# A change to a kernel

A Trainium2 kernel in raw Bass. Each change is traced through the code before it is run; then its result is given, and at the end why.

## The inputs

The reference program's inputs, by name, type and shape:

~~~text
x: float32 [16, 224, 512]
ctx_768: float32 [16, 750, 384]
L0_xattn_Wq: float32 [512, 512]
L0_xattn_bq: float32 [512]
L0_xattn_Wk: float32 [512, 384]
L0_xattn_bk: float32 [512]
L0_xattn_Wv: float32 [512, 384]
L0_xattn_bv: float32 [512]
L0_xattn_Wo: float32 [512, 512]
L0_xattn_bo: float32 [512]
L0_ffn_w1: float32 [8, 512, 256]
L0_ffn_b1: float32 [8, 256]
L0_ffn_w2: float32 [8, 256, 512]
L0_ffn_b2: float32 [8, 512]
L0_ffn_centroids: float32 [8, 512]
L0_ffn_w_route: float32 [8, 512]
~~~

## The kernel

This version passes the check below. Parts that the changes do not touch are left out, as marked.

~~~python
from contextlib import ExitStack
import concourse.bass as bass
from concourse import mybir
F32 = mybir.dt.float32
F32R = mybir.dt.float32r
ALU = mybir.AluOpType
ACT = mybir.ActivationFunctionType
AX = mybir.AxisListType
P = 128
B, NQ, D = 16, 224, 512
NKV, C = 750, 384
H, HD = 16, 32
SCALE = 1.0 / float(HD) ** 0.5
EPS = 1e-5
DC, CC = D // P, C // P
QT, QP = 2, NQ // 2
KT, KP = 6, NKV // 6
# ... lines 18 to 23 left out
I32 = mybir.dt.int32
RSQRT_SEED = float(0x5F3759DF)
RSQRT_STEPS = 12
SCRATCH = {}
def rsqrt(dve, done, before, src, eps, guard, v, y, tmp, first=0, last=RSQRT_STEPS):
# ... lines 29 to 31 left out
    for _ in range(3):
# ... lines 33 to 42 left out
def wait_all(eng, *waits):
    counts = [n if isinstance(n, int) else eng.snap(eng.to_reg(n)) for _, n in waits]
    for (semaphore, _), n in zip(waits, counts):
# ... lines 46 to 52 left out
PROLOGUE = (["xT0", "xT1"] + [k + s for s in ("_0", "_1") for k in ("K0", "K1", "Q")]
# ... lines 54 to 59 left out
        if kind[0] in "xV" or (t >= 2 and kind in ("K0", "K1", "Q")) or (t == 3 and kind == "mT"):
            return False
    return True
def unit_table():
# ... lines 64 to 68 left out
    base = {"prologue": 0, "first": len(PROLOGUE)}
# ... lines 70 to 81 left out
def attention_phase(nc, x, ctxT, wqT, bq, wkT, bk, wvT, bv, woT, bo, ident, x1):
    with ExitStack() as es:
        def sb(name, shape, dt=F32):
            return es.enter_context(nc.sbuf_tensor(name, shape, dt))
        def sem(name):
            return es.enter_context(nc.semaphore(name))
# ... lines 88 to 94 left out
        ones = sb("ones", [P, HD])
# ... lines 96 to 108 left out
        psum_p = sb("psum_p", [P, GH, NQ])
        mx, mneg = sb("mx", [P, 2 * GH]), sb("mneg", [2 * GH, QP], F32R)
        o_s, rec = sb("o_s", [P, NQ]), sb("rec", [P, NQ])
        oT_h, oT_l = sb("oT_h", [P, NG, NQ], F32R), sb("oT_l", [P, NG, NQ], F32R)
        S = es.enter_context(nc.psum_tensor("S", [P, 3, 512], F32))
        X = es.enter_context(nc.psum_tensor("X", [P, 2, 512], F32))
        O = es.enter_context(nc.psum_tensor("O", [P, 512], F32))
        M = es.enter_context(nc.psum_tensor("M", [P, 2, 512], F32))
        w_in = [sem(f"w_in_{n}") for n in "kqvo"]
        c_in = sem("c_in")
        cleared = sem("cleared")
        w_hi, w_lo = sem("w_hi"), sem("w_lo")
# ... lines 121 to 133 left out
        m_in = sem("m_in")
        x_full, max_done = sem("x_full"), sem("max_done")
        s_full, exp_done = sem("s_full"), sem("exp_done")
        pv_done = sem("pv_done")
        sum_step = sem("sum_step")
        ocopy_done, on_done = sem("ocopy_done"), sem("on_done")
        oh_done, ol_done = sem("oh_done"), sem("ol_done")
        xv = x.rearrange("(b t p) d -> b p t d", t=QT, p=QP)
        SCRATCH["acc"] = nc.dram_tensor("acc", (B * NQ + P, D), F32, kind="Internal").ap()
        x1v = x1.rearrange("(b t p) d -> b p t d", t=QT, p=QP)
        accv = SCRATCH["acc"][0:B * NQ, :].rearrange("(b t p) d -> b p t d", t=QT, p=QP)
        ctxv = ctxT.rearrange("b (c p) n -> b c p n", p=P)
        raw_k = pr[:].rearrange("p a b c n -> p (a b c n)")[:, 0:CC * D]
        raw_q = pr[:].rearrange("p a b c n -> p (a b c n)")[:, CC * D:CC * D + DC * D]
        raw_v = v01[:].rearrange("p a n -> p (a n)")
        raw_o = v23[:].rearrange("p a b n -> p (a b n)")[:, 0:DC * D]
        def v_of(t, par):
# ... lines 151 to 153 left out
        def batches(eng, one):
            one(0, "first", 0)
            with eng.Fori(0, (B - 2) // 2) as pair:
                one(pair * 2 + 1, "mid", 1)
                one(pair * 2 + 2, "mid", 0)
            one(B - 1, "last", 1)
        def has(part, t, kind):
            return (t, kind) in PARTS[part]
        def wait_full(eng, part, b, t, kind):
            bank, count = misc(part, b, t, kind)
            eng.wait_ge(misc_full[bank], count + 1)
            return bank
        def wait_freed(eng, part, b, t, *kinds):
            for semaphore, count in freed(part, b, t, *kinds):
                eng.wait_ge(semaphore, count)
        def freed(part, b, t, *kinds):
            last = dict(misc(part, b, t, kind) for kind in kinds)
            return [(misc_free[bank], count + 1) for bank, count in last.items()]
# ... lines 172 to 175 left out
        with nc.Block() as block:
            @block.sync
            def _(sp):
                def load_w(n, dst, src):
                    sp.dma_start(dst.rearrange("p (c n) -> p c n", n=D),
                                 src.rearrange("(c p) n -> p c n", p=P)).then_inc(w_in[n], 16)
# ... lines 182 to 185 left out
                def stack_q(t):
                    for row, src in ((0, qh_s), (HD, qh_s), (2 * HD, ql_s)):
                        sp.dma_start(qst[row:row + HD, GH * t:GH * (t + 1), :].bitcast(F32),
                                     src[:, :].bitcast(F32)).then_inc(qst_in, 16)
                def stack_k(t):
                    for row, src in ((0, kh_s), (2 * HD, kh_s), (HD, kl_s)):
                        sp.dma_start(kst[row:row + HD, GH * t:GH * (t + 1), :].bitcast(F32),
                                     src[:, :].bitcast(F32)).then_inc(kst_in, 16)
# ... lines 194 to 200 left out
                for dst, src in ((id_s[:, :], ident), (bk_s[:, :], bk), (bq_s[:, :], bq), (bv_s[:, :], bv),
                                 (bo_s[:, :], bo.partition_broadcast(P))):
                    sp.dma_start(dst, src).then_inc(c_in, 16)
# ... lines 204 to 250 left out
                sp.wait_ge(x1_out, 32 * (B - 1))
                load_x(B - 1)
                wait_freed(sp, "epilogue", 0, 0, "O0", "O1")
                sp.dma_start(x1v[B - 1], xb[0:QP, :, :]).then_inc(x1_out, 16)
                sp.dma_start(accv[B - 1], xb[0:QP, :, :]).then_inc(x1_out, 16)
                sp.wait_ge(x1_out, 32 * B)
            @block.gpsimd
            def _(pool):
                def ctx_lo_part(b, c):
                    pool.wait_ge(ctx_hi, CC * b + c + 1)
                    pool.tensor_tensor(out=ctx_l[:, c, :], in0=ctx_r[:, c % 2, :], in1=ctx_h[:, c, :],
                                       op=ALU.subtract).then_inc(ctx_lo, 1)
                def add_chunk(g, p, buf):
                    pool.wait_ge(exp_done, 12 * g + 4 * p + 4)
                    tiles = [pr[0:KP, buf, :, i, :] for i in range(2)]
                    if p == 0:
                        pool.tensor_tensor(out=psum_p[0:KP, :, :], in0=tiles[0], in1=tiles[1],
                                           op=ALU.add).then_inc(sum_step, 1)
                        return
                    for i in range(2):
                        pool.wait_ge(sum_step, 5 * g + 2 * p - 1 + i)
                        pool.tensor_tensor(out=psum_p[0:KP, :, :], in0=psum_p[0:KP, :, :], in1=tiles[i],
                                           op=ALU.add).then_inc(sum_step, 1)
                def add_bo():
                    for qt in range(QT):
                        pool.tensor_tensor(out=xb[0:QP, qt, :], in0=xb[0:QP, qt, :], in1=bo_s[0:QP, :],
                                           op=ALU.add).then_inc(bo_added, 1)
# ... lines 278 to 301 left out
                pool.wait_ge(x_in, 16 * 2 * B)
                add_bo()
            @block.scalar
            def _(act):
                def w_split(dst, raw, scale, n):
                    act.wait_ge(w_in[n], 16)
                    act.activation(dst[:, :, :], raw.rearrange("p (c n) -> p c n", n=D), ACT.Copy,
                                   scale=scale).then_inc(w_hi, 1)
# ... lines 310 to 317 left out
                def k_hi(part, b, t, kind, g, tg, i):
                    off, w = KHALF[i]
                    bank = wait_full(act, part, b, t, kind)
                    act.activation(kh_s[:, off:off + w], M[:, bank, 0:w], ACT.Identity,
                                   bias=bk_s[:, tg:tg + 1]).then_inc(kh_done, 1)
                def q_hi(part, b, t, kind, g, tg):
                    bank = wait_full(act, part, b, t, kind)
                    act.activation(qh_s[:, :], M[:, bank, 0:NQ], ACT.Identity,
                                   bias=bq_s[:, tg:tg + 1]).then_inc(qh_done, 1)
                def max_out(part, b, t):
                    bank, _ = misc(part, b, t, "mT")
# ... lines 329 to 444 left out
            def _(dve):
# ... lines 446 to 470 left out
                def xT_rest(part, b, t, i, n):
                    bank, _ = misc(part, b, t, f"xT{i}")
# ... lines 473 to 477 left out
                def k_lo(part, b, t, kind, g, tg, i):
                    off, w = KHALF[i]
                    bank, _ = misc(part, b, t, kind)
# ... lines 481 to 484 left out
                def q_lo(part, b, t, kind, g, tg):
                    bank, _ = misc(part, b, t, kind)
# ... lines 487 to 515 left out
                def normalise(part, b, t, g):
                    bank, count = misc(part, b, t, "den")
# ... lines 518 to 600 left out
            def _(pe):
                def claim(part, b, t, kind):
                    bank, count = misc(part, b, t, kind)
# ... lines 604 to 648 left out
                def transpose_max(part, b, t, g):
                    bank, full = claim(part, b, t, "mT")
                    pe.wait_ge(max_done, 8 * (g + 1))
                    pe.transpose(M[0:2 * GH, bank, 0:QP], mx[0:QP, :], id_s[0:QP, 0:QP]).then_inc(full, 1)
# ... lines 653 to 656 left out
                pe.wait_ge(w_lo, 1)
                for g in range(2):
                    project_k("prologue", 0, 0, f"K0_{g}", g, 0)
                    project_k("prologue", 0, 0, f"K1_{g}", g, 1)
                    if g == 0:
                        pe.wait_ge(w_lo, 2)
# ... lines 663 to 665 left out
                pe.wait_ge(w_lo, 3)
# ... lines 667 to 672 left out
                pe.wait_ge(w_lo, 4)
# ... lines 674 to 782 left out
                values(4 * B - 1, NG - 1, 1, 2)
                denominators("epilogue", 0, 0, 4 * B - 1)
                for qt in range(QT):
                    project_o("epilogue", 0, 0, qt, B)
E, DE = 8, 256
FT = E * DE // P
TB = 512
NM = TB // P
# ... lines 791 to 804 stand in the diff
            return es.enter_context(nc.sbuf_tensor(name, shape, dt))
        def sem(name):
            return es.enter_context(nc.semaphore(name))
        acc = SCRATCH["acc"]
        xn_d = nc.dram_tensor("xn_d", (DUMP + P, ROW), F32, kind="Internal").ap()
        w1_h, w1_l = sb("w1_h", [P, E, DC, DE], F32R), sb("w1_l", [P, E, DC, DE], F32R)
        w2_h, w2_l = sb("w2_h", [P, E, 2, D], F32R), sb("w2_l", [P, E, 2, D], F32R)
        b1_s, b1_hl = sb("b1_s", [P, 2 * E]), sb("b1_hl", [P, E, DE], F32R)
        b1_th, b1_tl = sb("b1_th", [2 * E, P], F32R), sb("b1_tl", [2 * E, P], F32R)
        rows = sb("rows", [P, 2, NM, ROW])
        xTf = sb("xTf", [P, DC, TB])
        stage = sb("stage", [P, 2, 2 * D])
        id_s = sb("id2_s", [P, P])
# ... lines 818 to 825 stand in the diff
        vrec, settled = sb("bvrec", [P, NM]), sb("bsettled", [P, 1])
# ... lines 827 to 837 stand in the diff
        table_i, empty = sb("table_i", [P, SLOTS], I32), sb("empty", [P, SLOTS])
        xg = sb("xg", [P, XG, ROW])
        xTs = sb("xTs", [P, 2, 2, DC, P], F32R)
        hid = sb("hid", [P, 2, DE])
        hTs = sb("hTs", [P, 2, 2, 2, P], F32R)
# ... lines 843 to 851 stand in the diff
        Y = es.enter_context(nc.psum_tensor("Y", [P, 2, 512], F32))
        fold = [Y[:, 0, :], Y[:, 1, :], M[:, 0, :], M[:, 1, :]]
        c_in, b1_in, b2_in = sem("c_in"), sem("b1_in"), sem("b2_in")
        made, cleared, masks = sem("made"), sem("ecleared"), sem("masks")
        b1_full, b1_hi, b1_lo, b1_both = sem("b1_full"), sem("b1_hi"), sem("b1_lo"), sem("b1_both")
        dump_out = sem("dump_out")
        cent_ss, newton_c, cent_done = sem("cent_ss"), sem("newton_c"), sem("cent_done")
        rw_full, rw_done = sem("rw_full"), sem("rw_done")
        w_in = [sem("ew_in0"), sem("ew_in1")]
        w_hi, w_lo = sem("ew_hi"), sem("ew_lo")
# ... lines 862 to 866 left out
        route, gap_exp = sem("route"), sem("gap_exp")
        place, sums_full = sem("place"), sem("sums_full")
        hot, hot_used = sem("hot"), sem("hot_used")
        table_done, which_done = sem("table_done"), sem("which_done")
        g_in = [sem(f"g_in{n}") for n in range(XG)]
        gate_read = sem("gate_read")
        t_full, xh_done, xl_done = sem("t_full"), sem("xh_done"), sem("xl_done")
# ... lines 874 to 880 stand in the diff
        pieces = []
        for e in range(E):
            for i, (w, hi, lo, n) in enumerate(((w1, w1_h, w1_l, DE), (w2, w2_h, w2_l, D))):
                raw = stage[:, i, :].rearrange("p (c n) -> p c n", n=n)
                pieces.append((w[e].rearrange("(c p) n -> p c n", p=P), hi[:, e], lo[:, e], raw))
        with nc.Block() as block:
            @block.sync
# ... lines 888 to 906 stand in the diff
                sp.wait_ge(b1_hi, 1)
                sp.dma_start(b1_hl[0:1, :, :].bitcast(F32), b1_th[:, :].bitcast(F32)).then_inc(b1_both, 16)
                sp.wait_ge(b1_lo, 1)
                sp.dma_start(b1_hl[1:2, :, :].bitcast(F32), b1_tl[:, :].bitcast(F32)).then_inc(b1_both, 16)
# ... lines 911 to 925 stand in the diff
            @block.gpsimd
            def _(pool):
                pool.memset(xg[:, 0, :], 0.0).then_inc(cleared, 1)
                pool.memset(b1_hl[:, :, :].bitcast(F32), 0.0).then_inc(cleared, 1)
                pool.memset(ones[:, :], 1.0).then_inc(made, 1)
                pool.memset(ones_r[:, :].bitcast(F32), 1.0).then_inc(made, 1)
                pool.iota(iota[:, :], [[1, P]], base=0, channel_multiplier=0,
                          allow_small_or_imprecise_dtypes=True).then_inc(made, 1)
                pool.iota(lane[:, :], [[1, 1]], base=DUMP + 1, channel_multiplier=1,
                          allow_small_or_imprecise_dtypes=True).then_inc(made, 1)
                pool.iota(token[:, :], [[P, NT]], base=1, channel_multiplier=1,
# ... lines 937 to 946 stand in the diff
                        pool.wait_ge(gate_read, i - XG + 1)
                    pool.indirect_dma_start(out=xg[:, i % XG, :], out_offset=None, in_=xn_d[:, :],
                                            in_offset=bass.IndirectOffsetOnAxis(ap=table_i[:, i:i + 1], axis=0)
                                            ).then_inc(g_in[i % XG], 16)
                pool.wait_ge(row_out[0], 16 * 4)
                pool.wait_ge(row_out[1], 16 * 3)
                pool.wait_ge(dump_out, 32)
                pool.wait_ge(table_done, 1)
# ... lines 955 to 969 stand in the diff
                    _, hi, _, raw = pieces[n]
# ... lines 971 to 977 stand in the diff
                act.activation(rw[:, :, :], HT[:, 0, 0:2 * E * DC].rearrange("p (c e) -> p c e", e=2 * E),
                               ACT.Copy).then_inc(rw_done, 1)
                for k in range(NB):
                    for c in range(DC):
                        act.wait_ge(fold_full, DC * k + c + 1)
                        if c == 0 and k:
                            act.wait_ge(lg_full, k)
                        act.activation(xTf[:, c, :], fold[c], ACT.Copy).then_inc(fold_out, 1)
                    w_part(2 * k)
                    act.wait_ge(route, ROUTE_STEPS * k + GAP_STEP)
                    act.activation(gap[:, :], gap[:, :], ACT.Exp).then_inc(gap_exp, 1)
                    w_part(2 * k + 1)
                for n in range(2 * NB, W_PIECES):
                    w_part(n)
                def x_high(i):
# ... lines 993 to 995 left out
                    act.activation(xTs[:, 0, i % 2, :, :], M[:, i % 2, :].rearrange("p (c n) -> p c n", n=P),
# ... lines 997 to 1002 left out
                def h_high(i):
                    act.wait_ge(ht_full, i + 1)
                    if i >= 2:
                        act.wait_ge(y_full, i - 1)
                    act.activation(hTs[:, 0, i % 2, :, :], HT[:, i % 2, 0:DE].rearrange("p (c n) -> p c n", n=P),
                                   ACT.Copy).then_inc(hh_done, 1)
# ... lines 1009 to 1017 stand in the diff
                x_high(1)
                gelu(0)
                h_high(0)
                for i in range(TILES):
                    if i + 2 < TILES:
                        x_high(i + 2)
                    if i + 1 < TILES:
                        gelu(i + 1)
                        h_high(i + 1)
                    y_scale(i)
            @block.vector
            def _(dve):
                def over_e(ap):
                    return ap.broadcast_to([P, NM, E])
                dve.wait_ge(made, 6)
                dve.tensor_scalar(upper[:, :], iota[:, :], float(DUMP + 1), lane[:, 0:1], ALU.add,
                                  ALU.is_gt).then_inc(masks, 1)
                dve.wait_ge(cent_ss, 1)
                rsqrt(dve, newton_c, 0, css[:, :], NORM_EPS2, ALU.max, cve[:, :], cinv[:, :], ctmp[:, :])
                dve.tensor_scalar(rc[0:E, :], rc[0:E, :], cinv[:, 0:1], None, ALU.mult).then_inc(cent_done, 1)
                dve.wait_ge(b1_hi, 1)
                dve.tensor_tensor(out=b1_tl[:, :], in0=HT[0:2 * E, 1, 0:P], in1=b1_th[:, :],
                                  op=ALU.subtract).then_inc(b1_lo, 1)
                def normalise(k):
                    x = rows[:, k % 2, :, :]
                    r = rs[:, k % 2, :]
                    n = LN_STEPS * k
                    dve.wait_ge(x_in[k % 2], 16 * (k // 2 + 1))
                    for m in range(NM):
                        dve.bn_stats(stats[:, m, :], x[:, m, 0:D]).then_inc(ln_stat, 1)
# ... lines 1048 to 1052 left out
                    dve.tensor_scalar(ve[:, 0:NM], mv[:, :, 1], EPS, None, ALU.add).then_inc(newton, 1)
                    dve.wait_ge(newton, n + 1)
                    dve.reciprocal(vrec[:, :], ve[:, 0:NM]).then_inc(newton, 1)
                    dve.wait_ge(newton, n + 2)
                    dve.scalar_tensor_tensor(out=ve[:, NM:2 * NM], in0=mv[:, :, 1], scalar=float(D), in1=vrec[:, :],
                                             op0=ALU.mult, op1=ALU.mult).then_inc(newton, 1)
# ... lines 1059 to 1061 left out
                    dve.tensor_scalar(r.bitcast(I32), ve[:, :].bitcast(I32), 1, None,
                                      ALU.logical_shift_right).then_inc(newton, 1)
                    dve.wait_ge(newton, n + 5)
                    dve.tensor_scalar(r.bitcast(I32), r.bitcast(I32), -1.0, RSQRT_SEED, ALU.mult,
                                      ALU.add).then_inc(newton, 1)
                    for i in range(3):
                        dve.wait_ge(newton, n + 6 + 3 * i)
                        dve.tensor_tensor(out=rtmp[:, :], in0=r, in1=r, op=ALU.mult).then_inc(newton, 1)
                        dve.wait_ge(newton, n + 7 + 3 * i)
                        dve.scalar_tensor_tensor(out=rtmp[:, :], in0=rtmp[:, :], scalar=-0.5, in1=ve[:, :],
                                                 op0=ALU.mult, op1=ALU.mult).then_inc(newton, 1)
                        dve.wait_ge(newton, n + 8 + 3 * i)
                        dve.scalar_tensor_tensor(out=r, in0=rtmp[:, :], scalar=1.5, in1=r, op0=ALU.add,
                                                 op1=ALU.mult).then_inc(newton, 1)
                    dve.wait_ge(newton, n + LN_STEPS)
                    for m in range(NM):
                        dve.tensor_scalar(x[:, m, 0:D], x[:, m, 0:D], mv[:, m, 0:1], r[:, m:m + 1], ALU.subtract,
                                          ALU.mult).then_inc(xn_done, 1)
                def choose(k):
                    n = ROUTE_STEPS * k
# ... lines 1082 to 1088 stand in the diff
                    dve.wait_ge(route, n + 1)
                    dve.tensor_tensor(out=logit[:, :, :], in0=logit[:, :, :], in1=lg[:, :, E:2 * E],
                                      op=ALU.add).then_inc(route, 1)
                    dve.wait_ge(route, n + 2)
                    dve.tensor_copy(settled[:, :], id_s[:, 0:1])
                    for m in range(NM):
                        dve.max(top8[:, m, :], logit[:, m, :]).then_inc(route, 1)
                    dve.wait_ge(route, n + 6)
                    dve.tensor_tensor(out=gap[:, :], in0=top8[:, :, 1], in1=top8[:, :, 0],
                                      op=ALU.subtract).then_inc(route, 1)
                    dve.tensor_tensor(out=cand[:, :, :], in0=logit[:, :, :], in1=over_e(top8[:, :, 0:1]),
                                      op=ALU.is_equal).then_inc(route, 1)
                    dve.wait_ge(route, n + 8)
                    dve.tensor_tensor(out=cand[:, :, :], in0=cand[:, :, :], in1=first_of[:, :, :],
                                      op=ALU.mult).then_inc(route, 1)
                    dve.wait_ge(route, n + 9)
                    dve.tensor_reduce(best[:, :], cand[:, :, :], AX.X, ALU.max).then_inc(route, 1)
                    dve.wait_ge(route, n + 10)
                    dve.tensor_tensor(out=p1, in0=cand[:, :, :], in1=over_e(best[:, :].unsqueeze(2)),
                                      op=ALU.is_equal).then_inc(route, 1)
                    dve.wait_ge(route, n + 11)
                    dve.tensor_tensor(out=cand[:, :, :], in0=logit[:, :, :], in1=over_e(top8[:, :, 1:2]),
                                      op=ALU.is_ge).then_inc(route, 1)
                    dve.wait_ge(route, n + 12)
                    dve.tensor_tensor(out=cand[:, :, :], in0=cand[:, :, :], in1=p1, op=ALU.subtract).then_inc(route, 1)
                    dve.wait_ge(route, n + 13)
                    dve.tensor_tensor(out=cand[:, :, :], in0=cand[:, :, :], in1=first_of[:, :, :],
                                      op=ALU.mult).then_inc(route, 1)
                    dve.wait_ge(route, n + 14)
                    dve.tensor_reduce(best[:, :], cand[:, :, :], AX.X, ALU.max).then_inc(route, 1)
# ... lines 1119 to 1138 stand in the diff
                for k in range(NB):
                    if k + 1 < NB:
# ... lines 1141 to 1194 stand in the diff
                        dve.wait_ge(hot_used, j - HOTS + 1)
                    dve.tensor_scalar(hot_row[:, j % HOTS, :], iota[:, :], low[:, j:j + 1], None,
                                      ALU.is_equal).then_inc(hot, 1)
                    dve.tensor_scalar(hot_col[:, j % HOTS, :], iota[:, 0:SLOTS], high[:, j:j + 1], token[:, t:t + 1],
                                      ALU.is_equal, ALU.mult).then_inc(hot, 1)
# ... lines 1200 to 1206 stand in the diff
                    dve.wait_ge(xh_done, i + 1)
                    dve.tensor_tensor(out=xTs[:, 1, i % 2, :, :], in0=M[:, i % 2, :].rearrange("p (c n) -> p c n", n=P),
                                      in1=xTs[:, 0, i % 2, :, :], op=ALU.subtract).then_inc(xl_done, 1)
                def h_low(i):
                    dve.wait_ge(hh_done, i + 1)
                    dve.tensor_tensor(out=hTs[:, 1, i % 2, :, :],
                                      in0=HT[:, i % 2, 0:DE].rearrange("p (c n) -> p c n", n=P),
                                      in1=hTs[:, 0, i % 2, :, :], op=ALU.subtract).then_inc(hl_done, 1)
                def expert_of(i):
                    return dve.value_load(which_i[0:1, i:i + 1], min_val=0, max_val=E - 1)
                def gate_column(i, e):
                    dve.wait_ge(g_in[i % XG], 16 * (i // XG + 1))
                    if i >= 4:
                        dve.wait_ge(y_done, i - 3)
                    dve.tensor_copy(gate_c[:, i % 4:i % 4 + 1], xg[:, i % XG, bass.ds(e + D, 1)]).then_inc(gate_read, 1)
                def y_bias(i, e):
# ... lines 1223 to 1225 left out
                    dve.tensor_tensor(out=y_raw[:, i % 2, :], in0=Y[:, i % 2, :], in1=b2_all[:, e, :],
                                      op=ALU.add).then_inc(y_read, 1)
                dve.wait_ge(which_done, 1)
# ... lines 1229 to 1234 left out
                for i in range(TILES):
                    if i + 2 < TILES:
                        x_low(i + 2)
                    y_bias(i, e)
                    if i + 1 < TILES:
# ... lines 1240 to 1243 left out
            def _(pe):
                pe.wait_ge(c_in, 16 * 4)
                pe.transpose(HT[0:2 * E, 1, 0:P], b1_s[:, :], id_s[:, :]).then_inc(b1_full, 1)
                pe.wait_ge(cent_done, 1)
                for c in range(DC):
                    last = pe.transpose(HT[:, 0, 2 * E * c:2 * E * (c + 1)], rc[:, P * c:P * (c + 1)], id_s[0:2 * E, 0:2 * E])
                last.then_inc(rw_full, 1)
                pe.wait_ge(rw_done, 1)
                for k in range(NB):
                    pe.wait_ge(xn_done, NM * (k + 1))
                    for c in range(DC):
                        if k:
                            pe.wait_ge(fold_out, DC * (k - 1) + c + 1)
# ... lines 1257 to 1260 left out
                    pe.wait_ge(fold_out, DC * (k + 1))
                    if k >= 2:
                        pe.wait_ge(route, ROUTE_STEPS * (k - 2) + 2)
                    for m in range(NM):
                        for c in range(DC):
                            last = pe.matmul(HP[:, k % 2, 2 * E * m:2 * E * (m + 1)], xTf[:, c, P * m:P * (m + 1)],
                                             rw[:, c, :], start=c == 0, stop=c == DC - 1)
# ... lines 1268 to 1276 stand in the diff
                    pe.wait_ge(hot, 2 * (j + 1))
                    pe.matmul(HT[:, 0, 0:SLOTS], hot_row[:, j % HOTS, :], hot_col[:, j % HOTS, :], start=j == 0,
                              stop=j == 2 * NT - 1).then_inc(hot_used, 1)
                def fold_x(i):
                    pe.wait_ge(g_in[i % XG], 16 * (i // XG + 1))
                    if i >= 2:
                        pe.wait_ge(xl_done, i - 1)
                    for c in range(DC):
                        last = pe.transpose(M[:, i % 2, P * c:P * (c + 1)], xg[:, i % XG, P * c:P * (c + 1)], id_s[:, :])
                    last.then_inc(t_full, 1)
                def up(i, e):
# ... lines 1288 to 1292 left out
                    for c in range(DC):
                        pe.matmul(h, xTs[:, 0, i % 2, c, :], w1_h[:, e, c, :], start=False, stop=False)
                        pe.matmul(h, xTs[:, 0, i % 2, c, :], w1_l[:, e, c, :], start=False, stop=False)
                        last = pe.matmul(h, xTs[:, 1, i % 2, c, :], w1_h[:, e, c, :], start=False, stop=c == DC - 1)
                    last.then_inc(h_full, 1)
                def fold_h(i):
# ... lines 1299 to 1301 left out
                    for j in range(2):
                        last = pe.transpose(HT[:, i % 2, P * j:P * (j + 1)], hid[:, i % 2, P * j:P * (j + 1)], id_s[:, :])
# ... lines 1304 to 1316 left out
                pe.wait_ge(which_done, 1)
                pe.wait_ge(table_done, 1)
                pe.wait_ge(b1_both, 32)
                pe.wait_ge(w_lo, W_PIECES)
# ... lines 1321 to 1340 left out
    order = np.arange(D).reshape(NG, GH, HD).transpose(0, 2, 1).reshape(-1)
# ... lines 1342 to 1371 left out
~~~

## The check

Each version is built for the chip and then run in the instruction-level simulator with its race detector on. The run must end, and the outputs must be finite and agree with the reference within bounds. A version can fail by a data race, a semaphore race, a deadlock, NaN or inf, wrong values, a read of memory that it has not written, or a refusal by the build. The simulator fills memory that was never written with NaN and refuses most reads of bytes that still belong to an earlier tile.

## Change 1, to the kernel above

~~~diff
--- before.py
+++ after.py
@@ -791,14 +791,15 @@
 NB = B * NQ // TB
 NT = B * NQ // P
 NORM_EPS2 = 1e-24
-TILES = (2 * B * NQ + E * (P - 1)) // P
-SLOTS = 64
+HALF_TILES = (B * NQ + E * (P - 1)) // P
+TILES = 2 * HALF_TILES
+SLOTS = 72
 ROW = D + E
 DUMP = B * NQ
 W_PIECES = 2 * E
-XG = 3
-HOTS = 16
-LN_STEPS, ROUTE_STEPS, GAP_STEP = 15, 23, 7
+XG, YO = 6, 4
+HOTS = 14
+LN_STEPS, ROUTE_STEPS, GAP_STEP = 15, 22, 7
 def expert_phase(nc, x1, w1, b1, w2, b2, centroids, w_route, ident, gates_dram, out):
     with ExitStack() as es:
         def sb(name, shape, dt=F32):
@@ -818,8 +819,8 @@
         upper, ones, ones_r = sb("upper", [P, P]), sb("ones2", [P, P]), sb("ones_r", [P, P], F32R)
         iota, lane, token = sb("iota", [P, P]), sb("lane", [P, 1]), sb("token", [P, NT])
         first_of = sb("first_of", [P, NM, E])
-        rc, rw = sb("rc", [2 * E, D]), sb("rw", [P, DC, 2 * E])
-        squares = sb("squares", [E, D])
+        rc, rw = xTf[0:2 * E, 1, :], sb("rw", [P, DC, 2 * E])
+        squares = xTf[0:E, 0, :]
         css, cve, cinv, ctmp = sb("css", [E, 1]), sb("cve", [E, 1]), sb("cinv", [E, 1]), sb("ctmp", [E, 1])
         stats, mv = sb("bstats", [P, NM, 6]), sb("bmv", [P, NM, 2])
         ve, rs, rtmp = sb("bve", [P, 2 * NM]), sb("brs", [P, 2, 2 * NM]), sb("brtmp", [P, 2 * NM])
@@ -827,11 +828,9 @@
         logit, top8 = sb("logit", [P, NM, E]), sb("top8", [P, NM, 8])
         cand, best, gtmp = sb("cand", [P, NM, E]), sb("best", [P, NM]), sb("gtmp", [P, NM, E])
         gap, g1, g2 = sb("gap", [P, NM]), sb("g1", [P, NM]), sb("g2", [P, NM])
-        pick1, pick2, mask = sb("pick1", [P, NT, E]), sb("pick2", [P, NT, E]), sb("mask", [P, NT, E])
-        total, run = sb("total", [P, NT, E]), sb("run", [P, E, NT])
-        slot, prod = sb("slot", [P, NT, E]), sb("prod", [P, NT, E])
-        count, tiles_f = sb("count", [P, E], I32), sb("tiles_f", [P, E])
-        ends, bases = sb("ends", [P, E]), sb("bases", [P, E])
+        picks = sb("picks", [P, 2, NT, E])
+        count, tiles_f = sb("count", [P, 2, E], I32), sb("tiles_f", [P, 2, E])
+        ends, bases = sb("ends", [P, 2, E]), sb("bases", [P, 2, E])
         spot, spot_i, low_i = sb("spot", [P, 2 * NT]), sb("spot_i", [P, 2 * NT], I32), sb("low_i", [P, 2 * NT], I32)
         low, high = sb("low", [P, 2 * NT]), sb("high", [P, 2 * NT])
         past, which, which_i = sb("past", [1, SLOTS, E - 1]), sb("which", [1, SLOTS]), sb("which_i", [1, SLOTS], I32)
@@ -843,9 +842,12 @@
         gate_c = sb("gate_c", [P, 4])
         b2_all = rows[:].rearrange("p a m n -> p (a m n)")[:, 0:E * D].rearrange("p (e n) -> p e n", n=D)
         y_raw = stage[:, 0, :].rearrange("p (a n) -> p a n", n=D)
-        y_out = stage[:, 1, :].rearrange("p (a n) -> p a n", n=D)
+        spare = xg[:, 1:XG, :].rearrange("p a n -> p (a n)")[:, 0:8 * NT * E].rearrange("p (w i n) -> p w i n", w=4, i=2)
+        total, slot, prod = (spare[:, w].rearrange("p i (t e) -> p i t e", e=E) for w in range(3))
+        run = spare[:, 3].rearrange("p i (e t) -> p i e t", e=E)
+        y_out = xTf[:, 0:YO, :]
         hot_row = xTs[:].rearrange("p a b c n -> p (a b c) n")
-        hot_col = hTs[:].rearrange("p a b c n -> p (a b c n)").rearrange("p (s n) -> p s n", n=SLOTS)
+        hot_col = hTs[:].rearrange("p a b c n -> p (a b c n)")[:, 0:HOTS * SLOTS].rearrange("p (s n) -> p s n", n=SLOTS)
         M = es.enter_context(nc.psum_tensor("XT", [P, 2, 512], F32))
         HP = es.enter_context(nc.psum_tensor("HP", [P, 2, 512], F32))
         HT = es.enter_context(nc.psum_tensor("HT", [P, 2, 512], F32))
@@ -874,7 +876,7 @@
         h_full, gelu_done = sem("h_full"), sem("gelu_done")
         ht_full, hh_done, hl_done = sem("ht_full"), sem("hh_done"), sem("hl_done")
         y_full, y_read, y_done = sem("y_full"), sem("y_read"), sem("y_done")
-        added = sem("added")
+        added = [sem(f"added{n}") for n in range(YO)]
         out_done = sem("out_done")
         x1v = x1.rearrange("(k m p) d -> k p m d", m=NM, p=P)
         xnv = xn_d[0:DUMP, :].rearrange("(k m p) d -> k p m d", m=NM, p=P)
@@ -888,19 +890,11 @@
             def _(sp):
                 def load_x(k):
                     sp.dma_start(rows[:, k % 2, :, 0:D], x1v[k]).then_inc(x_in[k % 2], 16)
-                def load_w(n):
-                    if n >= 2:
-                        sp.wait_ge(w_hi, n - 1)
-                        sp.wait_ge(w_lo, n - 1)
-                    src, _, _, raw = pieces[n]
-                    sp.dma_start(raw, src).then_inc(w_in[n % 2], 16)
                 load_x(0)
                 for dst, src in ((rc[0:E, :], centroids), (rc[E:2 * E, :], w_route), (id_s[:, :], ident),
                                  (b1_s[:, :], b1)):
                     sp.dma_start(dst, src).then_inc(c_in, 16)
                 load_x(1)
-                load_w(0)
-                load_w(1)
                 sp.wait_ge(cleared, 2)
                 sp.dma_start(xn_d[DUMP:DUMP + P, :], xg[:, 0, :]).then_inc(dump_out, 16)
                 sp.dma_start(acc[DUMP:DUMP + P, :], xg[:, 0, 0:D]).then_inc(dump_out, 16)
@@ -911,15 +905,14 @@
                 for k in range(NB):
                     sp.wait_ge(route, ROUTE_STEPS * (k + 1))
                     sp.dma_start(xnv[k], rows[:, k % 2, :, :]).then_inc(row_out[k % 2], 16)
-                    load_w(2 * k + 2)
                     if k + 2 < NB:
                         sp.wait_ge(row_out[k % 2], 16 * (k // 2 + 1))
                         load_x(k + 2)
-                    load_w(2 * k + 3)
                 sp.wait_ge(row_out[0], 16 * 4)
                 sp.wait_ge(row_out[1], 16 * 3)
                 sp.dma_start(b2_all, b2.rearrange("(a e) n -> a e n", a=1).broadcast_to([P, E, D])).then_inc(b2_in, 16)
-                sp.wait_ge(added, 16 * TILES)
+                for n in range(YO):
+                    sp.wait_ge(added[n], 16 * len(range(n, TILES, YO)))
                 sp.dma_start(out.rearrange("(p q) d -> p (q d)", p=P),
                              acc[0:DUMP, :].rearrange("(p q) d -> p (q d)", p=P)).then_inc(out_done, 16)
                 sp.wait_ge(out_done, 16)
@@ -937,10 +930,18 @@
                           allow_small_or_imprecise_dtypes=True).then_inc(made, 1)
                 pool.iota(first_of[:, :, :], [[0, NM], [-1, E]], base=E, channel_multiplier=0,
                           allow_small_or_imprecise_dtypes=True).then_inc(made, 1)
+                def load_w(n):
+                    src, _, _, raw = pieces[n]
+                    pool.dma_start(raw, src).then_inc(w_in[n % 2], 16)
+                load_w(0)
+                load_w(1)
                 for n in range(W_PIECES):
                     _, hi, lo, raw = pieces[n]
                     pool.wait_ge(w_hi, n + 1)
                     pool.tensor_tensor(out=lo, in0=raw, in1=hi, op=ALU.subtract).then_inc(w_lo, 1)
+                    if n + 2 < W_PIECES:
+                        pool.wait_ge(w_lo, n + 1)
+                        load_w(n + 2)
                 def gather(i):
                     if i >= XG:
                         pool.wait_ge(t_full, i - XG + 1)
@@ -955,15 +956,16 @@
                 for i in range(XG):
                     gather(i)
                 for i in range(TILES):
+                    if i and i - 1 + XG < TILES:
+                        gather(i - 1 + XG)
+                    if i == HALF_TILES:
+                        for n in range(YO):
+                            pool.wait_ge(added[n], 16 * len(range(n, HALF_TILES, YO)))
                     pool.wait_ge(y_done, i + 1)
-                    if i:
-                        pool.wait_ge(added, 16 * i)
                     pool.indirect_dma_start(out=acc[:, :],
                                             out_offset=bass.IndirectOffsetOnAxis(ap=table_i[:, i:i + 1], axis=0),
-                                            in_=y_out[:, i % 2, :], in_offset=None,
-                                            compute_op=ALU.add).then_inc(added, 16)
-                    if i + XG < TILES:
-                        gather(i + XG)
+                                            in_=y_out[:, i % YO, :], in_offset=None,
+                                            compute_op=ALU.add).then_inc(added[i % YO], 16)
             @block.scalar
             def _(act):
                 def w_part(n):
@@ -971,7 +973,7 @@
                     act.wait_ge(w_in[n % 2], 16 * (n // 2 + 1))
                     act.activation(hi, raw, ACT.Copy).then_inc(w_hi, 1)
                 act.wait_ge(c_in, 16 * 4)
-                act.activation(squares[:, :], rc[0:E, :], ACT.Square, accum_out=css[:, :]).then_inc(cent_ss, 1)
+                act.activation(squares, rc[0:E, :], ACT.Square, accum_out=css[:, :]).then_inc(cent_ss, 1)
                 act.wait_ge(b1_full, 1)
                 act.activation(b1_th[:, :], HT[0:2 * E, 1, 0:P], ACT.Copy).then_inc(b1_hi, 1)
                 act.wait_ge(rw_full, 1)
@@ -1009,9 +1011,9 @@
                 def y_scale(i):
                     act.wait_ge(y_read, i + 1)
                     act.wait_ge(gate_read, i + 1)
-                    if i >= 2:
-                        act.wait_ge(added, 16 * (i - 1))
-                    act.activation(y_out[:, i % 2, :], y_raw[:, i % 2, :], ACT.Identity,
+                    if i >= YO:
+                        act.wait_ge(added[i % YO], 16 * (i // YO))
+                    act.activation(y_out[:, i % YO, :], y_raw[:, i % 2, :], ACT.Identity,
                                    scale=gate_c[:, i % 4:i % 4 + 1]).then_inc(y_done, 1)
                 act.wait_ge(table_done, 1)
                 x_high(0)
@@ -1082,7 +1084,7 @@
                     lg = HP[:, k % 2, 0:NM * 2 * E].rearrange("p (m e) -> p m e", e=2 * E)
                     r = rs[:, k % 2, NM:2 * NM]
                     ts = slice(NM * k, NM * (k + 1))
-                    p1, p2 = pick1[:, ts, :], pick2[:, ts, :]
+                    p1, p2 = picks[:, 0, ts, :], picks[:, 1, ts, :]
                     dve.wait_ge(lg_full, k + 1)
                     dve.tensor_tensor(out=logit[:, :, :], in0=lg[:, :, 0:E], in1=over_e(r.unsqueeze(2)),
                                       op=ALU.mult).then_inc(route, 1)
@@ -1119,20 +1121,18 @@
                     dve.wait_ge(route, n + 15)
                     dve.tensor_tensor(out=p2, in0=cand[:, :, :], in1=over_e(best[:, :].unsqueeze(2)),
                                       op=ALU.is_equal).then_inc(route, 1)
-                    dve.wait_ge(route, n + 16)
-                    dve.tensor_tensor(out=mask[:, ts, :], in0=p1, in1=p2, op=ALU.add).then_inc(route, 1)
                     dve.wait_ge(gap_exp, k + 1)
                     dve.tensor_scalar(g1[:, :], gap[:, :], 1.0, None, ALU.add).then_inc(route, 1)
+                    dve.wait_ge(route, n + 17)
+                    dve.reciprocal(g1[:, :], g1[:, :]).then_inc(route, 1)
                     dve.wait_ge(route, n + 18)
-                    dve.reciprocal(g1[:, :], g1[:, :]).then_inc(route, 1)
+                    dve.tensor_tensor(out=g2[:, :], in0=gap[:, :], in1=g1[:, :], op=ALU.mult).then_inc(route, 1)
                     dve.wait_ge(route, n + 19)
-                    dve.tensor_tensor(out=g2[:, :], in0=gap[:, :], in1=g1[:, :], op=ALU.mult).then_inc(route, 1)
-                    dve.wait_ge(route, n + 20)
                     dve.tensor_tensor(out=gtmp[:, :, :], in0=p1, in1=over_e(g1[:, :].unsqueeze(2)),
                                       op=ALU.mult).then_inc(route, 1)
                     dve.tensor_tensor(out=cand[:, :, :], in0=p2, in1=over_e(g2[:, :].unsqueeze(2)),
                                       op=ALU.mult).then_inc(route, 1)
-                    dve.wait_ge(route, n + 22)
+                    dve.wait_ge(route, n + 21)
                     dve.tensor_tensor(out=rows[:, k % 2, :, D:ROW], in0=gtmp[:, :, :], in1=cand[:, :, :],
                                       op=ALU.add).then_inc(route, 1)
                 normalise(0)
@@ -1141,54 +1141,63 @@
                         normalise(k + 1)
                     choose(k)
                 def by_t(ap):
-                    return ap.rearrange("p (t e) -> p t e", e=E)
+                    return ap.rearrange("p (i t e) -> p i t e", i=2, e=E)
                 dve.wait_ge(sums_full, 1)
-                dve.tensor_copy(total[:, :, :], by_t(M[:, 1, 0:NT * E])).then_inc(place, 1)
+                dve.tensor_copy(total[:, :, :, :], by_t(M[:, 1, 0:2 * NT * E])).then_inc(place, 1)
                 dve.wait_ge(place, 1)
-                for e in range(E):
-                    dve.tensor_tensor_scan(run[:, e, :], ones[:, 0:NT], total[:, :, e], 0.0, ALU.mult,
-                                           ALU.add).then_inc(place, 1)
-                dve.wait_ge(place, 9)
-                dve.tensor_scalar(count[:, :], run[:, :, NT - 1], float(P - 1), None, ALU.add).then_inc(place, 1)
-                dve.wait_ge(place, 10)
-                dve.tensor_scalar(count[:, :], count[:, :], 7, None, ALU.logical_shift_right).then_inc(place, 1)
-                dve.wait_ge(place, 11)
-                dve.tensor_copy(tiles_f[:, :], count[:, :]).then_inc(place, 1)
-                dve.wait_ge(place, 12)
-                dve.tensor_tensor_scan(ends[:, :], ones[:, 0:E], tiles_f[:, :], 0.0, ALU.mult, ALU.add).then_inc(place, 1)
-                dve.wait_ge(place, 13)
-                dve.tensor_tensor(out=bases[:, :], in0=ends[:, :], in1=tiles_f[:, :], op=ALU.subtract).then_inc(place, 1)
-                dve.tensor_tensor(out=prod[:, :, :], in0=by_t(M[:, 0, 0:NT * E]), in1=total[:, :, :],
+                for i in range(2):
+                    for e in range(E):
+                        dve.tensor_tensor_scan(run[:, i, e, :], ones[:, 0:NT], total[:, i, :, e], 0.0, ALU.mult,
+                                               ALU.add).then_inc(place, 1)
+                dve.wait_ge(place, 17)
+                dve.tensor_scalar(count[:, :, :], run[:, :, :, NT - 1], float(P - 1), None, ALU.add).then_inc(place, 1)
+                dve.wait_ge(place, 18)
+                dve.tensor_scalar(count[:, :, :], count[:, :, :], 7, None, ALU.logical_shift_right).then_inc(place, 1)
+                dve.wait_ge(place, 19)
+                dve.tensor_copy(tiles_f[:, :, :], count[:, :, :]).then_inc(place, 1)
+                dve.wait_ge(place, 20)
+                for i in range(2):
+                    dve.tensor_tensor_scan(ends[:, i, :], ones[:, 0:E], tiles_f[:, i, :], float(HALF_TILES * i),
+                                           ALU.mult, ALU.add).then_inc(place, 1)
+                dve.wait_ge(place, 22)
+                dve.tensor_tensor(out=bases[:, :, :], in0=ends[:, :, :], in1=tiles_f[:, :, :],
                                   op=ALU.subtract).then_inc(place, 1)
-                dve.wait_ge(place, 15)
-                dve.tensor_tensor(out=prod[:, :, :], in0=prod[:, :, :], in1=run[:, :, :].rearrange("p e t -> p t e"),
-                                  op=ALU.add).then_inc(place, 1)
-                dve.wait_ge(place, 16)
-                dve.scalar_tensor_tensor(out=slot[:, :, :], in0=bases[:, :].unsqueeze(1).broadcast_to([P, NT, E]),
-                                         scalar=float(P), in1=prod[:, :, :], op0=ALU.mult, op1=ALU.add).then_inc(place, 1)
-                for i, pick in enumerate((pick1, pick2)):
-                    dve.wait_ge(place, 17 + 2 * i)
-                    dve.tensor_tensor(out=prod[:, :, :], in0=pick[:, :, :], in1=slot[:, :, :],
-                                      op=ALU.mult).then_inc(place, 1)
-                    dve.wait_ge(place, 18 + 2 * i)
-                    dve.tensor_reduce(spot[:, NT * i:NT * (i + 1)], prod[:, :, :], AX.X, ALU.add).then_inc(place, 1)
-                dve.wait_ge(place, 21)
+                dve.tensor_tensor(out=prod[:, :, :, :], in0=by_t(M[:, 0, 0:2 * NT * E]), in1=total[:, :, :, :],
+                                  op=ALU.subtract).then_inc(place, 1)
+                dve.wait_ge(place, 24)
+                for i in range(2):
+                    dve.tensor_tensor(out=prod[:, i, :, :], in0=prod[:, i, :, :],
+                                      in1=run[:, i, :, :].rearrange("p e t -> p t e"), op=ALU.add).then_inc(place, 1)
+                dve.wait_ge(place, 26)
+                for i in range(2):
+                    dve.scalar_tensor_tensor(out=slot[:, i, :, :], in0=bases[:, i, :].unsqueeze(1).broadcast_to([P, NT, E]),
+                                             scalar=float(P), in1=prod[:, i, :, :], op0=ALU.mult,
+                                             op1=ALU.add).then_inc(place, 1)
+                dve.wait_ge(place, 28)
+                dve.tensor_tensor(out=prod[:, :, :, :], in0=picks[:, :, :, :], in1=slot[:, :, :, :],
+                                  op=ALU.mult).then_inc(place, 1)
+                dve.wait_ge(place, 29)
+                dve.tensor_reduce(spot[:, :].rearrange("p (i t) -> p i t", i=2), prod[:, :, :, :], AX.X,
+                                  ALU.add).then_inc(place, 1)
+                dve.wait_ge(place, 30)
                 dve.tensor_copy(spot_i[:, :], spot[:, :]).then_inc(place, 1)
-                dve.wait_ge(place, 22)
+                dve.wait_ge(place, 31)
                 dve.tensor_scalar(low_i[:, :], spot_i[:, :], P - 1, None, ALU.bitwise_and).then_inc(place, 1)
-                dve.wait_ge(place, 23)
+                dve.wait_ge(place, 32)
                 dve.tensor_scalar(spot_i[:, :], spot_i[:, :], 7, None, ALU.logical_shift_right).then_inc(place, 1)
                 dve.tensor_copy(low[:, :], low_i[:, :]).then_inc(place, 1)
-                dve.wait_ge(place, 25)
+                dve.wait_ge(place, 34)
                 dve.tensor_copy(high[:, :], spot_i[:, :]).then_inc(place, 1)
-                dve.tensor_tensor(out=past[:, :, :],
-                                  in0=iota[0:1, 0:SLOTS].unsqueeze(2).broadcast_to([1, SLOTS, E - 1]),
-                                  in1=ends[0:1, 0:E - 1].unsqueeze(1).broadcast_to([1, SLOTS, E - 1]),
-                                  op=ALU.is_ge).then_inc(place, 1)
-                dve.wait_ge(place, 27)
-                dve.tensor_reduce(which[:, :], past[:, :, :], AX.X, ALU.add).then_inc(place, 1)
-                dve.wait_ge(place, 28)
-                dve.tensor_copy(which_i[:, :], which[:, :]).then_inc(which_done, 1)
+                for i in range(2):
+                    tiles = slice(HALF_TILES * i, HALF_TILES * (i + 1))
+                    dve.tensor_tensor(out=past[:, tiles, :],
+                                      in0=iota[0:1, tiles].unsqueeze(2).broadcast_to([1, HALF_TILES, E - 1]),
+                                      in1=ends[0:1, i, 0:E - 1].unsqueeze(1).broadcast_to([1, HALF_TILES, E - 1]),
+                                      op=ALU.is_ge).then_inc(place, 1)
+                dve.wait_ge(place, 37)
+                dve.tensor_reduce(which[:, 0:TILES], past[:, 0:TILES, :], AX.X, ALU.add).then_inc(place, 1)
+                dve.wait_ge(place, 38)
+                dve.tensor_copy(which_i[:, 0:TILES], which[:, 0:TILES]).then_inc(which_done, 1)
                 for j in range(2 * NT):
                     t = j % NT
                     if j >= HOTS:
@@ -1200,7 +1209,7 @@
                 dve.wait_ge(hot_used, 2 * NT)
                 dve.tensor_scalar(empty[:, :], HT[:, 0, 0:SLOTS], 0.0, lane[:, 0:1], ALU.is_equal,
                                   ALU.mult).then_inc(place, 1)
-                dve.wait_ge(place, 29)
+                dve.wait_ge(place, 39)
                 dve.scalar_tensor_tensor(out=table_i[:, :], in0=HT[:, 0, 0:SLOTS], scalar=-1.0, in1=empty[:, :],
                                          op0=ALU.add, op1=ALU.add).then_inc(table_done, 1)
                 def x_low(i):
@@ -1268,9 +1277,9 @@
                     last.then_inc(lg_full, 1)
                 pe.wait_ge(masks, 1)
                 pe.wait_ge(route, ROUTE_STEPS * NB)
-                flat = mask[:, :, :].rearrange("p t e -> p (t e)")
-                pe.matmul(M[:, 1, 0:NT * E], ones[:, :], flat, start=True, stop=True)
-                pe.matmul(M[:, 0, 0:NT * E], upper[:, :], flat, start=True, stop=True).then_inc(sums_full, 1)
+                flat = picks[:, :, :, :].rearrange("p i t e -> p (i t e)")
+                pe.matmul(M[:, 1, 0:2 * NT * E], ones[:, :], flat, start=True, stop=True)
+                pe.matmul(M[:, 0, 0:2 * NT * E], upper[:, :], flat, start=True, stop=True).then_inc(sums_full, 1)
                 pe.wait_ge(b1_hi, 1)
                 pe.wait_ge(b1_lo, 1)
                 for j in range(2 * NT):
~~~

### Trace

1. The diff, in order.
   - Constants: HALF_TILES, TILES, SLOTS 72, XG 6, YO 4, HOTS 14, ROUTE_STEPS 22.
   - `rc` and `squares` become views of `xTf`.
   - `picks` replaces `pick1`, `pick2` and `mask`; `count`, `tiles_f`, `ends` and `bases` gain a half axis.
   - `total`, `slot`, `prod` and `run` move into `xg[:, 1:XG]`; `y_out` moves into `xTf`; `hot_col` is cut to HOTS * SLOTS.
   - `added` becomes four semaphores.
   - Weight loads move from SP to Pool.
   - Gathers move ahead of scatters; Pool no longer waits for `added` between scatters except at `i == HALF_TILES`.
   - `y_scale` waits per slot. `choose` loses the mask step. Placement is done per half. The sum matmuls widen.

2. Constants. B*NQ = 3584, so HALF_TILES = (3584 + 1016) // 128 = 35 and TILES = 70. Per half, the sum of the rounded-up expert counts is at most 4600/128, so at most 35 tiles. SLOTS 72 covers 70. `hot_col` needs 14*72 = 1008 of the 1024 elements in `hTs`, and `hot_row` uses 14 of 16 rows. The sum matmuls are 2*28*8 = 448 fp32 columns, inside one 512-column bank.

3. Does `xTf` hold `rc` safely? The DMAs write it and `c_in` 64 gates ACT. `cent_ss` gates DVE, `cent_done` gates the PE transposes, and `rw_full` gates ACT, whose first `xTf` copy stands after that wait. `squares` completes with `cent_ss`, which the same chain covers. Closed by `act.wait_ge(rw_full, 1)`.

4. Do the scratch views in `xg` meet a gather or the dump load? The views take 1792 of 2600 elements from slot 1 on; the zero memset and both dump DMAs use slot 0. Pool waits `table_done`, which DVE raises after `place` 39, later than the last read of `prod` (30). No overlap remains.

5. Route counts. The steps are 1, 2, four `max` (6), 7, 8, 9, 10, p1 11, 12, 13, 14, best 15, p2 16, g1 add 17, reciprocal 18, g2 19, gtmp 20, cand 21, rows 22. The waits n+17, n+18, n+19 and n+21 each name the needed producer. The dropped wait n+16 also guarded p2, but n+17 follows it. For k = 6 the last value is 154 = 22*7, which PE and SP await.

6. Place counts. They run: copy 1, sixteen scans 17, add 18, shift 19, copy 20, two ends 22, bases 23, prod 24, run adds 26, slots 28, product 29, reduce 30, spot_i 31, low_i 32, shift 33, low 34, high 35, past 37, which 38, empty 39. Every wait matches. `prod = by_t(M[:, 0, ...]) - total` has one PSUM input, which the Trainium skill's PSUM page allows. The operands with three free dimensions are contiguous or plain views.

7. Placement values. `upper` is true for column > partition, so the matmul gives an exclusive prefix. Adding `run` minus `total` gives the rank of each pick among its expert's picks within its half. `ends` for half 1 starts at 35, so its spots start at 4480 and stay below 8960. `past` compares tiles 35..69 with `ends[0:1, 1, ...]`. `which` stays in 0..7, and indices 70 and 71 are never loaded.

8. Weight loads. First trip: loads 0 and 1, then `w_hi` 1, subtract, `w_lo` 1, load 2 into `stage[:, 0]`. Both readers of piece 0 have finished. Middle n = 8 loads piece 10 in the same way. Last: n = 13 loads 15; 14 and 15 load nothing. ACT `w_part(2)` needs load 2, which needs only `w_hi` 1, so there is no cycle. SP's `load_x(k + 2)` still waits `row_out`.

9. Gathers. Trip 1 issues gather 6 after `t_full` and `gate_read` 1; trip 64 issues gather 69. Slot i-6 has been consumed, and each `g_in[n]` has one load in flight. `y_done` i, already met in the previous trip, implies `gate_read` i, so Pool cannot block ACT here.

10. `y_out` and `added`. y_scale(4) waits `added[0]` 16, scatter 0; y_scale(37) waits `added[1]` 144, scatters 1, 5, ..., 33. At i = 35 the waits are 9, 9, 9, 8 times 16, which is 35 scatters. SP waits 18, 18, 17, 17, which is 70. Scatter i+4 cannot be issued before scatter i is complete, so each semaphore serves one DMA at a time. The earlier `xTf` reads by PE precede `table_done`.

11. SBUF. `rc`, `squares` and seven 896-byte arrays leave; `xg` grows by 6240 bytes and `picks` is 1792. The net is a small decrease, so no space sum is needed.

12. Can two scatters in flight touch the same rows of `acc`? The removed line is `pool.wait_ge(added, 16 * i)`. Now scatters i+1 to i+3 may be issued while scatter i runs. A real token appears once per half, and the wait at 35 separates its two appearances. Empty slots differ: `empty` is `lane` where the table is zero and `table_i` subtracts 1, so lane p of every padded tile names row DUMP + p.

13. Follow the padding. A half holds 3584 rows in 35*128 = 4480 slots, so 896 are padding. The last tile of each expert is padded in its upper lanes, and tiles past `ends[7]` are padded in all 128 lanes. For example, if 32 tiles are used in half 0, tiles 32, 33 and 34 all accumulate into rows 3584..3711. Scatter 33 waits only `y_done` 34, and y_scale(33) waited for scatter 29, not for 32.

14. Does the queue order them? The Trainium skill's DMA page says two DMAs through the same engine are not ordered, and that an accumulating DMA beside another access to the same bytes must wait for the earlier DMA's semaphore. No printed wait does so between neighbours. The dump rows of `xn_d` are zero with zero gates, so zeros are added and `out` omits them; values stay correct, but the accesses are unordered.

15. Weighing. Counts, shapes, aliases and values agree, and no cycle appears. The unordered read-modify-writes of the `acc` dump rows arise from padding that every input has. A detector that follows DRAM accesses by range or by row would meet them; one that skips indirect accumulates, or takes one queue as ordered, would let the version through. The forecast is a data race on `acc`, with a pass as the real alternative.

Verdict before the run: it fails with a data race (chance of passing: 42 in 100).

### Result

The version failed with a data race.

~~~text
RaceCondition: Single-core race (core 0)
READ(acc) without proper synchronization with prior op WRITE(acc) that updates added3 to 80, but this READ only waited on added3 >= 64. Both are SDMA packets (numbered per (queue, engine) ring, over the whole run, in the order their producers registered them): prior is packet #60 on SWDGE queue 0 (qPoolDynamic) engine 12; current is packet #66 on SWDGE queue 0 (qPoolDynamic) engine 12: same ring (engine 12), but no packet from #60 up to (not including) #66 carries DMB, and a bit on the later packet itself orders nothing before it. Remedy: DMB on the earlier packet (or one between them) if the  [cut]
Prior Instruction I-6917 :  PL DMACopy out=[dt.float32@acc_set:[[512, 3712], [1, 512]]] in=[dt.float32@xTf_set+1536:[[2048, 128], [1, 512]], dt.int32@table_i_set+19:[[72, 128], [1, 1]], R[Pool_last_index_6915]] queue=qPoolDynamic mode=Copy oob_is_err=True cce_op=AluOpType.add single_packet=False ant_dge_precooked=False  update:S[added3]+=16
Current Instruction I-6944 :  PL DMACopy out=[dt.float32@acc_set:[[512, 3712], [1, 512]]] in=[dt.float32@xTf_set+1024:[[2048, 128], [1, 512]], dt.int32@table_i_set+22:[[72, 128], [1, 1]], R[Pool_last_index_6942]] queue=qPoolDynamic mode=Copy oob_is_err=True cce_op=AluOpType.add single_packet=False ant_dge_precooked=False  update:S[added2]+=16
~~~

## Trying a fix

Step 12 found it: every padded tile adds into the same 128 dump rows. Scatter 19 raises `added3` to 80; scatter 22, on `added2`, knows only `added3 >= 64`, scatter 15. Padding rows per `i % YO` restore disjointness without chaining scatters. The message is cut in its remedy.

~~~diff
--- before.py
+++ after.py
@@ -140,5 +140,5 @@
         oh_done, ol_done = sem("oh_done"), sem("ol_done")
         xv = x.rearrange("(b t p) d -> b p t d", t=QT, p=QP)
-        SCRATCH["acc"] = nc.dram_tensor("acc", (B * NQ + P, D), F32, kind="Internal").ap()
+        SCRATCH["acc"] = nc.dram_tensor("acc", (B * NQ + YO * P, D), F32, kind="Internal").ap()
         x1v = x1.rearrange("(b t p) d -> b p t d", t=QT, p=QP)
         accv = SCRATCH["acc"][0:B * NQ, :].rearrange("(b t p) d -> b p t d", t=QT, p=QP)
@@ -808,5 +808,5 @@
             return es.enter_context(nc.semaphore(name))
         acc = SCRATCH["acc"]
-        xn_d = nc.dram_tensor("xn_d", (DUMP + P, ROW), F32, kind="Internal").ap()
+        xn_d = nc.dram_tensor("xn_d", (DUMP + YO * P, ROW), F32, kind="Internal").ap()
         w1_h, w1_l = sb("w1_h", [P, E, DC, DE], F32R), sb("w1_l", [P, E, DC, DE], F32R)
         w2_h, w2_l = sb("w2_h", [P, E, 2, D], F32R), sb("w2_l", [P, E, 2, D], F32R)
@@ -897,6 +897,8 @@
                 load_x(1)
                 sp.wait_ge(cleared, 2)
-                sp.dma_start(xn_d[DUMP:DUMP + P, :], xg[:, 0, :]).then_inc(dump_out, 16)
-                sp.dma_start(acc[DUMP:DUMP + P, :], xg[:, 0, 0:D]).then_inc(dump_out, 16)
+                for n in range(YO):
+                    pad = slice(DUMP + P * n, DUMP + P * (n + 1))
+                    sp.dma_start(xn_d[pad, :], xg[:, 0, :]).then_inc(dump_out, 16)
+                    sp.dma_start(acc[pad, :], xg[:, 0, 0:D]).then_inc(dump_out, 16)
                 sp.wait_ge(b1_hi, 1)
                 sp.dma_start(b1_hl[0:1, :, :].bitcast(F32), b1_th[:, :].bitcast(F32)).then_inc(b1_both, 16)
@@ -931,4 +933,7 @@
                 pool.iota(first_of[:, :, :], [[0, NM], [-1, E]], base=E, channel_multiplier=0,
                           allow_small_or_imprecise_dtypes=True).then_inc(made, 1)
+                pool.iota(empty[:, :].rearrange("p (a n) -> p a n", n=YO), [[0, SLOTS // YO], [P, YO]],
+                          base=DUMP + 1, channel_multiplier=1,
+                          allow_small_or_imprecise_dtypes=True).then_inc(made, 1)
                 def load_w(n):
                     src, _, _, raw = pieces[n]
@@ -952,5 +957,5 @@
                 pool.wait_ge(row_out[0], 16 * 4)
                 pool.wait_ge(row_out[1], 16 * 3)
-                pool.wait_ge(dump_out, 32)
+                pool.wait_ge(dump_out, 32 * YO)
                 pool.wait_ge(table_done, 1)
                 for i in range(XG):
@@ -1032,5 +1037,5 @@
                 def over_e(ap):
                     return ap.broadcast_to([P, NM, E])
-                dve.wait_ge(made, 6)
+                dve.wait_ge(made, 7)
                 dve.tensor_scalar(upper[:, :], iota[:, :], float(DUMP + 1), lane[:, 0:1], ALU.add,
                                   ALU.is_gt).then_inc(masks, 1)
@@ -1208,6 +1213,6 @@
                                       ALU.is_equal, ALU.mult).then_inc(hot, 1)
                 dve.wait_ge(hot_used, 2 * NT)
-                dve.tensor_scalar(empty[:, :], HT[:, 0, 0:SLOTS], 0.0, lane[:, 0:1], ALU.is_equal,
-                                  ALU.mult).then_inc(place, 1)
+                dve.scalar_tensor_tensor(out=empty[:, :], in0=HT[:, 0, 0:SLOTS], scalar=0.0, in1=empty[:, :],
+                                         op0=ALU.is_equal, op1=ALU.mult).then_inc(place, 1)
                 dve.wait_ge(place, 39)
                 dve.scalar_tensor_tensor(out=table_i[:, :], in0=HT[:, 0, 0:SLOTS], scalar=-1.0, in1=empty[:, :],
~~~

Padding of scatters 19 and 22 now goes to row groups 3 and 2; a reused group waits through `y_scale` for the scatter four tiles back. The highest index is 4095 in 4096 rows, and the dump rows are all zeroed before `dump_out` 128. `empty` holds the offsets, so SBUF does not grow. The remaining risks are an unprinted wait on `made` and a later fault past tile 22. Reporting 19 and 22 first suggests row-level tracking, so a pass is likely. Chance of passing: 82 in 100.

The patched version passed the check.

The run confirms that the race on `acc` is gone and that no later fault shows in the simulator; the patched version was not run on a chip. The patch cures the overlap of rows and still lets up to four scatters of one half be in flight with no wait between them. It costs 384 more rows in each DRAM tensor and six more zeroing DMAs. "restore disjointness" is wrong: the kernel before the change had shared rows and ordered scatters.

## Why change 1 failed

The change deleted `pool.wait_ge(added, 16 * i)`, which kept the shared dump rows safe in the earlier kernel. The rule comes from the message and the Trainium skill's DMA page: within one ring a later packet's read, here that of scatter 22, is not ordered after an earlier packet's write, here that of scatter 19, and an accumulate must wait for the earlier DMA's semaphore where both touch the same bytes.

By the code, a chip would add zeros (zero gates) to zeroed rows that `out` omits, so a lost add changes nothing. Only the checker objects.

The trace in hindsight. The forecast was right. Steps 12 and 13 decided it: the removed wait, up to three later scatters issued during one, and one common dump row per lane. Step 14 supplied the ordering rule that the message confirms for one ring. Its "between neighbours" is too wide by one pair: the wait at `i == HALF_TILES` orders scatter 34 before scatter 35.

The example tiles 32 to 34 were illustrative; the reported pair is 19 and 22. Step 15's doubt is settled: indirect accumulates are followed, and one queue is not taken as ordering a later packet's read after an earlier packet's write. The patched version keeps unordered scatters with disjoint rows and passed, so the check went by rows.

To carry over. When a wait between an accumulating DMA and another DMA is relaxed, check which bytes both can name, and for an indirect one the index values of padded lanes as well as real ones. Where nothing else orders the two, shared bytes need a semaphore wait between them, or each DMA in flight needs bytes of its own.
